# A change to a kernel

A Trainium2 kernel in raw Bass. Each change is traced through the code before it is run; then its result is given, and at the end why.

## The inputs

The reference program's inputs, by name, type and shape:

~~~text
L0_attn_x: float32 [4, 1024, 128]
L0_attn_wq: float32 [1024, 128]
L0_attn_wk: float32 [1024, 128]
L0_attn_wv: float32 [1024, 128]
L0_attn_wo: float32 [128, 1024]
L0_attn_q_norm_w: float32 [1024]
L0_attn_k_norm_w: float32 [1024]
L0_ffn_gamma: float32 [128]
L0_ffn_beta: float32 [128]
L0_ffn_Wg: float32 [8, 128]
L0_ffn_bg: float32 [8]
L0_ffn_W1: float32 [8, 512, 128]
L0_ffn_b1: float32 [8, 512]
L0_ffn_W2: float32 [8, 128, 512]
L0_ffn_b2: float32 [8, 128]
L0_c: float32 [4, 128]
L0_wmod: float32 [128, 768]
L1_attn_Wq: float32 [128, 128]
L1_attn_bq: float32 [128]
L1_attn_Wk: float32 [128, 128]
L1_attn_bk: float32 [128]
L1_attn_Wv: float32 [128, 128]
L1_attn_bv: float32 [128]
L1_attn_Wo: float32 [128, 128]
L1_attn_bo: float32 [128]
L1_ffn_ln1_weight: float32 [128]
L1_ffn_ln1_bias: float32 [128]
L1_ffn_ln2_weight: float32 [128]
L1_ffn_ln2_bias: float32 [128]
L1_ffn_qkv_weight: float32 [192, 128]
L1_ffn_proj_weight: float32 [128, 128]
L1_ffn_router_weight: float32 [8, 128]
L1_ffn_moe_w1: float32 [8, 128, 256]
L1_ffn_moe_w2: float32 [8, 256, 128]
L1_c: float32 [4, 128]
L1_wmod: float32 [128, 768]
~~~

## The kernel

This version passes the check below. Parts that the changes do not touch are left out, as marked.

~~~python
from contextlib import ExitStack
import numpy as np
import concourse.bass as bass
from concourse import mybir
F32 = mybir.dt.float32
BF16 = mybir.dt.bfloat16
F32R = mybir.dt.float32r
ALU = mybir.AluOpType
ACT = mybir.ActivationFunctionType
AX = mybir.AxisListType
P = 128
B, T, D = 4, 1024, 128
TPB = T // P
NT = B * TPB
CH = 512
NCH = B * T // CH
# ... lines 17 to 20 left out
PAIRS = H0 // 2
BLK = 64
NBLK = T // BLK
# ... lines 24 to 27 left out
H1, HD1 = 16, 8
QUADS = H1 // 4
KV2 = 4
QKV2 = H1 * HD1 + 2 * KV2 * HD1
Q_PART = (0, 0, 1, 1, 0, 2)
K_PART = (0, 1, 0, 1, 2, 0)
MROW = len(Q_PART) * HD1
KROWS = 96
# ... lines 36 to 41 left out
class Core:
# ... lines 43 to 48 left out
    def sems(self, ctx, prefix, *names):
        s = [self.nc.alloc_semaphore(f"{prefix}_{n}") for n in names]
        ctx.callback(self.clear, s)
        return s
    def clear(self, sems):
        self.nc.clear_and_free_semaphores(sems)
# ... lines 55 to 60 left out
def modulation_stage(nc, K, A):
    with ExitStack() as st:
# ... lines 63 to 75 left out
        (x_in, c_in, e_done, dve, cols_mm, rows_mm, rows_out) = K.sems(
            st, "mod", "x_in", "c_in", "exp", "dve", "cols_mm", "rows_mm", "rows_out")
        half = 3 * D
        with nc.Block() as block:
            @block.sync
            def _(sp):
                for i, (c, w) in enumerate((("L0_c", "L0_wmod"), ("L1_c", "L1_wmod"))):
                    sp.dma_start(cT[:, i, :], A[c]).then_inc(c_in, 16)
                    sp.dma_start(wmod[:, i, :], A[w]).then_inc(c_in, 16)
                sp.dma_start(K.x[:], A["L0_attn_x"].rearrange("b (t p) d -> p (b t) d", p=P)).then_inc(x_in, 16)
                sp.dma_start(K.ident[:], A["identity"]).then_inc(x_in, 16)
                sp.wait_ge(x_in, 32)
            @block.scalar
            def _(act):
                act.wait_ge(c_in, 64)
                nc.scalar.activation(ex[:], cT[:], ACT.Exp, scale=-1.0).then_inc(e_done, 1)
                act.wait_ge(cols_mm, 1)
                nc.scalar.copy(K.mod_cols[:], colp[:]).then_inc(e_done, 1)
            @block.vector
            def _(dve_):
# ... lines 96 to 120 left out
                for l in range(2):
                    for i, c in enumerate((GA, GB)):
# ... lines 123 to 132 left out
                for l in range(2):
                    for i, c in enumerate((GA, GB)):
# ... lines 135 to 152 left out
class Norm:
    def __init__(self, nc, K, name, src, hat, st):
        self.nc, self.K, self.src, self.hat = nc, K, src, hat
# ... lines 156 to 160 left out
        (self.st_done, self.mv_done, self.rs_done, self.hat_even, self.hat_odd, self.turned, self.turn_read) = K.sems(
            st, name, "stats", "meanvar", "rstd", "hat_even", "hat_odd", "turned", "turn_read")
    def statistics(self, dve, b):
        v = self.nc.vector
        for t in range(b * TPB, (b + 1) * TPB):
            v.bn_stats(self.stats[:, t, :], self.src[:, t, :]).then_inc(self.st_done, 1)
# ... lines 167 to 179 left out
    def normalised_even(self, act, b):
        act.wait_ge(self.rs_done, 4 * (b + 1))
        for t in range(b * TPB, (b + 1) * TPB, 2):
            self.nc.scalar.activation(self.hat[:, t, :], self.src[:, t, :], ACT.Identity, scale=self.rstd[:, t:t + 1],
                                      bias=self.shift[:, t:t + 1]).then_inc(self.hat_even, 1)
    def normalised_odd(self, dve, b):
        dve.wait_ge(self.rs_done, 4 * (b + 1))
        for t in range(b * TPB + 1, (b + 1) * TPB, 2):
            self.nc.vector.tensor_scalar(self.hat[:, t, :], self.src[:, t, :], self.rstd[:, t:t + 1],
                                         self.shift[:, t:t + 1], ALU.mult, ALU.add).then_inc(self.hat_odd, 1)
    def wait_normalised(self, eng, tiles):
        eng.wait_ge(self.hat_even, tiles // 2)
        eng.wait_ge(self.hat_odd, tiles // 2)
# ... lines 193 to 213 left out
            def _(dve):
                for b in range(B):
                    N.statistics(dve, b)
                for b in range(B):
                    N.normalised_odd(dve, b)
            @block.gpsimd
            def _(pool):
                for b in range(B):
                    N.deviation(pool, b)
            @block.tensor
            def _(pe):
                for b in range(B):
                    N.turn(pe, banks, b)
            @block.scalar
            def _(act):
                for b in range(B + 1):
                    if b < B:
                        N.normalised_even(act, b)
                    if b >= 1:
                        N.affine(act, banks, b - 1, K.mod_cols[:, layer, scale, b - 1:b],
                                 K.mod_cols[:, layer, shift, b - 1:b])
def double_norm_stage(nc, K, A, name, layer, scale, shift, arrays):
    with ExitStack() as st:
# ... lines 237 to 242 left out
        (aff_in, scaled, shifted) = K.sems(st, name, "affine_in", "scaled", "shifted")
        with nc.Block() as block:
            @block.sync
            def _(sp):
                for i, a in enumerate(arrays):
                    sp.dma_start(aff[:, i:i + 1], A[a].rearrange("(p a) -> p a", a=1)).then_inc(aff_in, 16)
                sp.wait_ge(aff_in, 32)
# ... lines 250 to 266 left out
            def _(pool):
                for b in range(B):
                    N1.deviation(pool, b)
                for b in range(B + 1):
                    if b < B:
                        pool.wait_ge(scaled, b + 1)
                        nc.gpsimd.tensor_tensor(K.nat[:, b * TPB:(b + 1) * TPB, :], hat[:, b * TPB:(b + 1) * TPB, :],
                                                bc(K.mod_rows[:, layer, b, shift, :], 1, TPB), ALU.add
                                                ).then_inc(shifted, 1)
                    if b >= 1:
                        N2.deviation(pool, b - 1)
            @block.tensor
            def _(pe):
                for b in range(B):
                    N2.turn(pe, banks, b)
            @block.scalar
            def _(act):
                act.wait_ge(aff_in, 32)
                for b in range(B):
                    N1.normalised_even(act, b)
                for b in range(B + 1):
                    if b < B:
                        N2.normalised_even(act, b)
                    if b >= 1:
                        N2.affine(act, banks, b - 1, aff[:, 0:1], aff[:, 1:2])
def last_norm_stage(nc, K, A, name, arrays):
    with ExitStack() as st:
# ... lines 294 to 297 left out
        (aff_in,) = K.sems(st, name + "w", "affine_in")
        with nc.Block() as block:
            @block.sync
            def _(sp):
                for i, a in enumerate(arrays):
                    sp.dma_start(aff[:, i:i + 1], A[a].rearrange("(p a) -> p a", a=1)).then_inc(aff_in, 16)
                sp.wait_ge(aff_in, 32)
            @block.vector
            def _(dve):
                for b in range(B):
                    N.statistics(dve, b)
                for b in range(B):
                    N.normalised_odd(dve, b)
            @block.gpsimd
            def _(pool):
                for b in range(B):
                    N.deviation(pool, b)
            @block.tensor
            def _(pe):
                for b in range(B):
                    N.turn(pe, banks, b)
            @block.scalar
            def _(act):
                act.wait_ge(aff_in, 32)
                for b in range(B + 1):
                    if b < B:
                        N.normalised_even(act, b)
                    if b >= 1:
                        N.affine(act, banks, b - 1, aff[:, 0:1], aff[:, 1:2])
def rms_stage(nc, K, A, st, hq, hk):
    with ExitStack() as s2:
# ... lines 329 to 338 left out
        rp = [K.sb(f"rrms_{part}", [U, CH], F32R, ctx=s2) for part in ("hi", "lo")]
# ... lines 340 to 343 left out
        (w_in, cst, g_mm, g_out, u_mm, z_done, s_mm, dve_s, root_done, b_mm, scaled) = K.sems(
            s2, "rms", "w_in", "const", "gram_mm", "gram_out", "u_mm", "z", "sum_mm", "dve", "root", "spread_mm",
            "scaled")
        with nc.Block() as block:
            @block.sync
            def _(sp):
                for i, w in enumerate(("L0_attn_wq", "L0_attn_wk")):
                    sp.dma_start(wn[:, i], A[w].rearrange("(c p) d -> p c d", p=P)).then_inc(w_in, 16)
            @block.gpsimd
            def _(pool):
                g = nc.gpsimd
                flat = mean[:].rearrange("p a b -> p (a b)")
                g.memset(flat, 0.0).then_inc(cst, 1)
                pool.wait_ge(cst, 1)
                g.memset(flat[:, ::U + 1], 1.0 / (H0 * HD0)).then_inc(cst, 1)
                g.tensor_copy(spread[:], bc(K.ident[0:U, 0:U], 2, P)).then_inc(cst, 1)
# ... lines 360 to 388 left out
            def _(act):
                act.wait_ge(g_mm, 1)
                nc.scalar.copy(gram[:], gp[:]).then_inc(g_out, 1)
                act.wait_ge(dve_s, 1)
                nc.scalar.activation(root[:], ms[:], ACT.Sqrt).then_inc(root_done, 1)
            @block.vector
            def _(dve):
                v = nc.vector
                for n, (c, i) in enumerate(units):
# ... lines 398 to 410 left out
                for n, (c, i) in enumerate(units):
# ... lines 412 to 414 left out
def window_attention_stage(nc, K, A):
    with ExitStack() as st:
        hq = K.sb("hq", [P, B * T], ctx=st)
        hk = K.sb("hk", [P, B * T], ctx=st)
# ... lines 419 to 425 left out
        qs = K.sb("qscale", [P, PAIRS], ctx=st)
        hb = K.nat[:, 0:TPB, :].rearrange("p t d -> p (t d)")
        qbd = K.sb("q_bd", [P, 2, NBLK, P], ctx=st)
        kk = K.sb("k_pad", [P, 2, BLK + T], ctx=st)
# ... lines 430 to 437 left out
        oT = K.sb("oT", [P, 2, T], ctx=st)
# ... lines 439 to 444 left out
        (w_in, qs_d, z_d) = K.sems(st, "win0", "w_in", "qscale", "zeros")
        with nc.Block() as block:
            @block.sync
            def _(sp):
                for dst, w in ((wq, "L0_attn_wqT"), (wk, "L0_attn_wkT"), (wv, "L0_attn_wvT")):
                    sp.dma_start(dst[:].rearrange("p c o -> p (c o)"), A[w]).then_inc(w_in, 16)
                sp.dma_start(wo[:], A["L0_attn_woT"].rearrange("(c p) d -> p c d", p=P)).then_inc(w_in, 16)
                sp.dma_start(nbias[:], A["neg_bias"]).then_inc(w_in, 16)
                sp.dma_start(qn[:, 0, :], A["L0_attn_q_norm_c"]).then_inc(w_in, 16)
                sp.dma_start(qn[:, 1, :], A["L0_attn_k_norm_c"]).then_inc(w_in, 16)
                sp.wait_ge(w_in, 7 * 16)
            @block.vector
            def _(dve):
                dve.wait_ge(w_in, 7 * 16)
                nc.vector.scalar_tensor_tensor(out=qs[:], in0=qn[:, 0, :], scalar=-HD0 ** -0.5, in1=qn[:, 1, :],
                                               op0=ALU.mult, op1=ALU.mult)
            @block.gpsimd
            def _(pool):
                nc.gpsimd.memset(qbd[:].rearrange("p a b c -> p (a b c)"), 0.0)
                nc.gpsimd.memset(kk[:, :, 0:BLK], 0.0)
                nc.gpsimd.memset(vs[0:BLK, :, 0, :], 0.0)
# ... lines 466 to 476 left out
        with nc.Fori(0, B) as b:
            with nc.Block() as block:
                @block.tensor
                def _(pe):
                    def project(n):
# ... lines 482 to 488 left out
                        tok = bass.ds(b * T + half * CH, CH)
                        if u < 4:
                            w, src = ((wq, hq), (wk, hk))[u // 2]
                            m = nc.tensor.matmul(pj[n % 2][:], w[:, h, :], src[:, tok], start=True, stop=True)
# ... lines 493 to 501 left out
                    for g in range(G + 4):
# ... lines 503 to 524 left out
                        if 3 <= g < G + 3:
# ... lines 526 to 533 left out
                            for i in range(4):
                                j = 4 * rr + i
                                src = (vs, vv)[j % 2][:, hh % 2, j // 2, :]
                                for a in range(2):
                                    m = nc.tensor.matmul(op[a * BLK:(a + 1) * BLK, i, :], src[:, a * HD0:(a + 1) * HD0],
# ... lines 539 to 549 left out
                def _(act):
                    def evacuate(n):
# ... lines 552 to 559 left out
                        if u < 2:
                            r = nc.scalar.activation(
                                qbd[0:BLK, h % 2, half * 8:half * 8 + 8, 0:BLK],
                                pj[n % 2][0:BLK, :].rearrange("p (j q) -> p j q", q=BLK), ACT.Copy, scale=qs[0:BLK, h:h + 1])
# ... lines 564 to 569 left out
                    nc.scalar.copy(hb, K.hT[:, bass.ds(b * T, T)]).then_inc(h_in, 1)
# ... lines 571 to 591 left out
                def _(dve):
                    v = nc.vector
                    def evacuate(n):
# ... lines 595 to 600 left out
                        v.tensor_scalar(qbd[BLK:P, h % 2, u * 8:u * 8 + 8, BLK:P],
                                        pj[n % 2][BLK:P, :].rearrange("p (j q) -> p j q", q=BLK),
                                        qs[BLK:P, h:h + 1], None, ALU.mult).then_inc(q_out, 1)
# ... lines 604 to 629 left out
                    for i in range(2):
                        v.tensor_tensor(tmp[:, i * CPT:(i + 1) * CPT, :], wp[i][:],
                                        bc(K.mod_rows[:, 0, bass.ds(b, 1), GA, :].rearrange("p a d -> p (a d)"), 1, CPT),
                                        ALU.mult).then_inc(xt, 1)
                    dve.wait_ge(xt, 2)
                    xs = K.x[:, bass.ds(b * TPB, TPB), :]
                    v.tensor_tensor(xs, xs, tmp, ALU.add)
                @block.gpsimd
                def _(pool):
                    for g in range(G):
                        pool.wait_ge(rsum, g + 1)
                        pb = pr[:, g % 4]
                        nc.gpsimd.tensor_tensor(pb, pb, bc(ri[:, g % 4, :], 2, P), ALU.mult).then_inc(normed, 1)
                @block.sync
                def _(sp):
                    for h in range(PAIRS):
                        sp.wait_ge(a_out, 6 * h + 6)
                        if h >= 2:
                            sp.wait_ge(pv_mm, GRP * (h - 1))
                        sp.dma_start(vs[BLK:P, h % 2], vv[0:BLK, h % 2]).then_inc(v_sh[h % 2], 16)
                        sp.dma_start(vs[0:BLK, h % 2, 1:TPB], vv[BLK:P, h % 2, 0:TPB - 1]).then_inc(v_sh[h % 2], 16)
                    sp.wait_ge(v_sh0, 16 * PAIRS)
                    sp.wait_ge(v_sh1, 16 * PAIRS)
            nc.all_engine_barrier(sems_to_clear=clear)
def routing_stage(nc, K, A, name, wgT, bias, b2, renormalise, M):
    with ExitStack() as st:
        wg = K.sb(name + "_wg", [P, E], ctx=st)
        bg = K.sb(name + "_bg", [P, E], ctx=st)
        b2f = K.sb(name + "_b2", [KROWS, D], ctx=st)
        b2r = K.sb(name + "_b2_rest", [KROWS, D], ctx=st)
        b2p = K.sb(name + "_b2_parts", [KROWS, 3, D], BF16, ctx=st)
# ... lines 661 to 674 left out
        sraw = K.sb(name + "_sraw", [KROWS, E * P], ctx=st)
# ... lines 676 to 678 left out
        (w_in, l_mm, dve, act_s, t_mm, t_out, b_mm, b_out, b2_in, b2_split) = K.sems(
            st, name, "w_in", "logits_mm", "dve", "act", "turned", "wT_out", "b2_mm", "b2_out", "b2_in",
            "b2_split")
        (s_in, hi_out, lo_out, zeroed, *m_in) = K.sems(
            st, name + "m", "sel_in", "hi_out", "lo_out", "zeroed", *(f"matrix_in{i}" for i in range(RAW)))
        matrices = [(w, part, e) for w, part in ((M.w1, M.w1_in), (M.w2, M.w2_in)) for e in range(E)]
        n_in = 2 + (bias is not None)
        n_chain = 11 + (bias is not None) + 4 * renormalise
        with nc.Block() as block:
            @block.sync
            def _(sp):
# ... lines 690 to 700 left out
                for i, (w, part, e) in enumerate(matrices):
                    if i >= RAW:
                        sp.wait_ge(lo_out, i - RAW + 1)
                    src = part[e] if part is M.w1_in else part[e].rearrange("(c p) d -> p c d", p=P)
                    dst = raw[:, i % RAW, :]
                    if part is M.w2_in:
                        dst = dst.rearrange("p (c d) -> p c d", d=D)
                    sp.dma_start(dst, src).then_inc(m_in[i % RAW], 16)
                sp.wait_ge(s_in, 16 * (1 + (M.b1_in is not None)))
            @block.gpsimd
            def _(pool):
                nc.gpsimd.memset(b2f[:], 0.0).then_inc(zeroed, 1)
                nc.gpsimd.memset(M.wT3[:], 0.0).then_inc(zeroed, 1)
                if b2 is not None:
                    pool.wait_ge(b2_in, 48)
                    split3(nc.gpsimd, pool, b2_split, 0, b2f[:], [b2p[:, j, :] for j in range(3)], b2r[:])
                for i, (w, part, e) in enumerate(matrices):
                    pool.wait_ge(hi_out, i + 1)
                    cs = slice(e * M.F, (e + 1) * M.F)
                    nc.gpsimd.tensor_tensor(w[1][:, cs], raw[:, i % RAW, :], w[0][:, cs].bitcast(F32),
                                            ALU.subtract).then_inc(lo_out, 1)
# ... lines 722 to 748 left out
            def _(act):
                act.wait_ge(dve, 2 + (bias is not None))
                nc.scalar.activation(ex[:], lg[:], ACT.Exp).then_inc(act_s, 1)
                for i, (w, part, e) in enumerate(matrices):
# ... lines 753 to 762 left out
            def _(dve_):
# ... lines 764 to 771 left out
                if bias is not None:
                    step(v.tensor_tensor(lg[:], lp[:], bc(bg[:], 1, NT), ALU.add))
                    src = lg
                else:
                    src = lp
                step(v.tensor_reduce(mx[:], src[:], AX.X, ALU.max))
                step(v.tensor_tensor(lg[:], src[:], bc(mx[:], 2, E), ALU.subtract))
# ... lines 779 to 810 left out
RAW = 4
class Experts:
    def __init__(self, K, A, name, F, w1, w2, b1, st):
        self.F, self.w1_in, self.w2_in, self.b1_in = F, w1, w2, b1
        self.w1 = [K.sb(f"{name}_w1{part}", [P, E * F], F32R, ctx=st) for part in ("hi", "lo")]
        self.w2 = [K.sb(f"{name}_w2{part}", [P, E * F], F32R, ctx=st) for part in ("hi", "lo")]
        self.b1 = K.sb(name + "_b1", [P, E * F // P], ctx=st)
        self.wT3 = K.sb(name + "_wT3", [KROWS, B * T], BF16, ctx=st)
        self.sel = K.sb(name + "_sel", [KROWS, E * P], BF16, ctx=st)
def expert_stage(nc, K, A, name, M, gelu, layer):
    F = M.F
    FC = F // P
    with ExitStack() as st:
        hs = [K.sb(f"{name}_h{part}", [P, 2, CH], F32R, ctx=st) for part in ("hi", "lo")]
        hf = K.sb(name + "_hid", [P, 3, CH], ctx=st)
        hid = [K.sb(f"{name}_hid_{part}", [P, 2, FC, CH], F32R, ctx=st) for part in ("hi", "lo")]
# ... lines 827 to 832 left out
        S = 2 * E
# ... lines 834 to 836 left out
        (hi0, lo0) = K.sems(st, name + "h", "h_hi", "h_lo")
        with nc.Block() as block:
            @block.scalar
            def _(act):
                nc.scalar.copy(hs[0][:, 0, :], K.hT[:, 0:CH]).then_inc(hi0, 1)
            @block.vector
            def _(dve):
                nc.vector.memset(K.hT[:, B * T:], 0.0)
                dve.wait_ge(hi0, 1)
                nc.vector.tensor_tensor(hs[1][:, 0, :], K.hT[:, 0:CH], hs[0][:, 0, :].bitcast(F32), ALU.subtract
                                        ).then_inc(lo0, 1)
        with nc.Fori(0, B) as b:
            def tokens(c):
                return K.hT[:, bass.ds(b * T + c * CH, CH)]
            def acc(c):
                return K.nat[:, bass.ds(b * TPB + c * CPT, CPT), :].rearrange("p t d -> p (t d)")
            with nc.Block() as block:
                @block.tensor
                def _(pe):
# ... lines 856 to 859 left out
                    for s in range(S + 1):
                        if s < S:
# ... lines 862 to 872 left out
                            nc.tensor.matmul(wp[:], M.sel[:, e * P:(e + 1) * P],
                                             M.wT3[:, bass.ds(b * T + c * CH, CH)], start=True, stop=True
# ... lines 875 to 886 left out
                def _(act):
                    for s in range(S):
# ... lines 889 to 901 left out
                        for i, split in enumerate(SPLITS):
                            if s == split:
                                nc.scalar.copy(hs[0][:, 1 - i, :], tokens(1 + i)).then_inc(h_hi, 1)
                @block.gpsimd
                def _(pool):
                    for k in range(S):
                        c, e = divmod(k, E)
                        if e:
                            pool.wait_ge(y_out, k + 1)
                            if e >= 2:
                                pool.wait_ge(y_sum, sums(k - 1))
                            nc.gpsimd.tensor_tensor(acc(c), acc(c), ym[:, k % 2, :], ALU.add).then_inc(y_sum, 1)
                @block.vector
                def _(dve):
# ... lines 916 to 924 left out
                    ts = bass.ds(b * TPB, TPB)
                    gate = K.mod_rows[:, layer, bass.ds(b, 1), GB, :].rearrange("p a d -> p (a d)")
# ... lines 927 to 931 left out
                    for s in range(S):
                        for f in range(FC):
                            n = s * FC + f
                            dve.wait_ge(g_out, n + 1)
                            if f == 0 and s >= 2:
                                dve.wait_ge(y_mm, s - 1)
                            v.tensor_copy(hid[0][:, s % 2, f, :], hf[:, n % 3, :]).then_inc(hid_hi, 1)
                            dve.wait_ge(hid_hi, n + 1)
                            v.tensor_tensor(hid[1][:, s % 2, f, :], hf[:, n % 3, :],
                                            hid[0][:, s % 2, f, :].bitcast(F32), ALU.subtract).then_inc(hid_lo, 1)
                        if s >= 1:
                            weigh(s - 1)
                        for i, split in enumerate(SPLITS):
                            if s == split:
                                dve.wait_ge(h_hi, i + 1)
                                v.tensor_tensor(hs[1][:, 1 - i, :], tokens(1 + i), hs[0][:, 1 - i, :].bitcast(F32),
                                                ALU.subtract).then_inc(h_lo, 1)
                    weigh(S - 1)
            nc.all_engine_barrier(sems_to_clear=clear)
        (gated, turned, added) = K.sems(st, name + "x", "gated", "turned", "added")
        with nc.Block() as block:
            @block.scalar
            def _(act):
                for c in range(NCH):
                    if c >= 2:
                        act.wait_ge(turned, c - 1)
                    nc.scalar.activation(ym[:, c % 2, :], K.nat[:, c * CPT:(c + 1) * CPT, :].rearrange("p t d -> p (t d)"),
                                         ACT.Identity, scale=K.mod_cols[:, layer, GB, c * CH // T:c * CH // T + 1]
                                         ).then_inc(gated, 1)
            @block.tensor
            def _(pe):
                for c in range(NCH):
                    pe.wait_ge(gated, c + 1)
                    if c >= 2:
                        pe.wait_ge(added, c - 1)
                    for t in range(CPT):
                        m = nc.tensor.transpose(yp[c % 2][:, t * P:(t + 1) * P], ym[:, c % 2, t * P:(t + 1) * P], K.ident[:])
                    m.then_inc(turned, 1)
            @block.vector
            def _(dve):
                for c in range(NCH):
                    dve.wait_ge(turned, c + 1)
                    h = K.x[:, c * CPT:(c + 1) * CPT, :]
                    nc.vector.tensor_tensor(h, h, yp[c % 2][:].rearrange("p (t d) -> p t d", d=D), ALU.add
                                            ).then_inc(added, 1)
def split3(v, eng, done, count, f, parts, r):
    v.tensor_copy(parts[0], f).then_inc(done, 1)
    eng.wait_ge(done, count + 1)
    v.tensor_tensor(r, f, parts[0], ALU.subtract).then_inc(done, 1)
    eng.wait_ge(done, count + 2)
    v.tensor_copy(parts[1], r).then_inc(done, 1)
# ... lines 983 to 989 stand in the diff
        bqs = K.sb("b1_qk_scaled", [P, 2], ctx=st)
        bv = K.sb("b1_v", [P, D], ctx=st)
        f = K.sb("qk_f", [P, 3, CH], ctx=st)
        r = K.sb("qk_r", [P, 2, CH], ctx=st)
        pa = K.sb("qk_parts", [P, 2, 3, CH], BF16, ctx=st)
        qp = [K.ps(f"qk_ps{i}", [P, CH], st) for i in range(2)]
        vp = [K.ps(f"v1_ps{i}", [P, CPT, D], st) for i in range(2)]
        (w_in, b_s, q_mm, f_out, split, q_stored, k_stored, v_mm, v_out) = K.sems(
            st, "qkv1", "w_in", "bias", "qk_mm", "qk_out", "split", "q_stored", "k_stored", "v_mm", "v_out")
# ... lines 999 to 1004 stand in the diff
                    sp.dma_start(w[:, i, :], A[n]).then_inc(w_in, 16)
                for i, n in enumerate(("L1_attn_bq", "L1_attn_bk")):
                    sp.dma_start(bqk[:, i:i + 1], A[n].rearrange("(p a) -> p a", a=1)).then_inc(w_in, 16)
                sp.dma_start(bv[:], A["L1_attn_bv"].partition_broadcast(P)).then_inc(w_in, 16)
                for n, (c, i) in enumerate(units):
                    sp.wait_ge(split, 4 * (n + 1))
                    sp.dma_start(parts_dram[i, :, :, c * CH:(c + 1) * CH].rearrange("a p t -> p a t"),
                                 pa[:, n % 2]).then_inc(stored[i], 16)
                    if c * CH >= (B - 1) * T:
                        sp.dma_start(parts_dram[i, :, :, c * CH + T:(c + 1) * CH + T].rearrange("a p t -> p a t"),
                                     pa[:, n % 2]).then_inc(stored[i], 16)
                for q in stored:
                    sp.wait_ge(q, 16 * (NCH + T // CH))
            @block.tensor
            def _(pe):
                pe.wait_ge(w_in, 16 * 6)
                for n, (c, i) in enumerate(units):
                    if n >= 2:
                        pe.wait_ge(f_out, n - 1)
                    nc.tensor.matmul(qp[n % 2][:], w[:, i, :], K.hT[:, c * CH:(c + 1) * CH],
                                     start=True, stop=True).then_inc(q_mm, 1)
                    if i == 1:
                        if c >= 2:
                            pe.wait_ge(v_out, c - 1)
                        for t in range(CPT):
                            m = nc.tensor.matmul(vp[c % 2][:, t, :], K.hT[:, c * CH + t * P:c * CH + (t + 1) * P],
                                                 w[:, 2, :], start=True, stop=True)
                        m.then_inc(v_mm, 1)
            @block.scalar
            def _(act):
                act.wait_ge(b_s, 1)
                for n, (c, i) in enumerate(units):
                    act.wait_ge(q_mm, n + 1)
                    if n >= 3:
                        act.wait_ge(split, 4 * (n - 2))
                    nc.scalar.activation(f[:, n % 3, :], qp[n % 2][:], ACT.Identity, bias=bqs[:, i:i + 1],
                                         scale=HD1 ** -0.5 if i == 0 else 1.0).then_inc(f_out, 1)
            @block.vector
            def _(dve):
                v = nc.vector
                dve.wait_ge(w_in, 16 * 6)
                v.tensor_copy(bqs[:, 1:2], bqk[:, 1:2])
                v.tensor_scalar(bqs[:, 0:1], bqk[:, 0:1], HD1 ** -0.5, None, ALU.mult).then_inc(b_s, 1)
                count = 0
                for n, (c, i) in enumerate(units):
                    dve.wait_ge(f_out, n + 1)
                    if n >= 2:
                        dve.wait_ge(stored[i], 16 * (c + max(0, c - (B - 1) * T // CH)))
                        dve.wait_ge(split, count)
                    count = split3(v, dve, split, count, f[:, n % 3, :], [pa[:, n % 2, j, :] for j in range(3)],
                                   r[:, n % 2, :])
                    if i == 1:
                        dve.wait_ge(v_mm, c + 1)
                        v.tensor_tensor(v_nat[:, c * CPT:(c + 1) * CPT, :], vp[c % 2][:], bc(bv[:], 1, CPT),
                                        ALU.add).then_inc(v_out, 1)
ATT_SEMS = ("loaded0", "loaded1", "loaded2", "loaded3", "m1_mm", "maxed", "m_turned", "m_neg", "m_split", "m_stored", "m_loaded",
            "s2_mm", "exp", "v_aug", "pv_mm", "o_out", "o_turned", "o_done", "o_rsum")
def full_attention_stage(nc, K, A):
    parts = nc.dram_tensor("qk_parts_dram", [2, 3, P, (B + 1) * T], BF16, kind="Internal").ap()
# ... lines 1064 to 1073 stand in the diff
        nm = K.sb("neg_max", [4 * TPB, P], ctx=st)
        nr = K.sb("neg_max_rest", [4 * TPB, P], ctx=st)
        mp = K.sb("neg_max_parts", [4 * TPB, 2, 3, P], BF16, ctx=st)
        ro = K.sb("o_rsum", [P, 2, CPT, 4], ctx=st)
        s1 = [K.ps(f"s1_ps{i}", [P, T], st) for i in range(2)]
# ... lines 1079 to 1092 stand in the diff
            h, qt = divmod(n, TPB)
            if k >= 2:
                pe.wait_ge(sm["maxed"], k - 1)
            for c in range(2):
                m = nc.tensor.matmul(s1[k % 2][:, c * CH:(c + 1) * CH], qs[0:KROWS, ring, h, qt * P:(qt + 1) * P],
                                     ks[0:KROWS, ring, h, c * CH:(c + 1) * CH], start=True, stop=True)
            m.then_inc(sm["m1_mm"], 1)
        def reduce_max(dve, sm, k, ring, n):
            dve.wait_ge(sm["m1_mm"], k + 1)
            nc.vector.tensor_reduce(mx[:, ring % 2, n:n + 1], s1[k % 2][:], AX.X, ALU.max).then_inc(sm["maxed"], 1)
        def turn_max(pe, sm, ring, units):
            pe.wait_ge(sm["maxed"], units)
            nc.tensor.transpose(mi[0:UNITS, 0, :], mx[:, ring % 2, :], K.ident[:]).then_inc(sm["m_turned"], 1)
        def negate_max(dve, sm, slot):
            dve.wait_ge(sm["m_turned"], slot + 1)
            if slot >= 1:
                dve.wait_ge(sm["m_split"], 4 * slot)
            nc.vector.tensor_scalar(nm[:], mi[0:UNITS, 0, :], -1.0, None, ALU.mult).then_inc(sm["m_neg"], 1)
        def split_max(pool, sm, ring, slot):
            pool.wait_ge(sm["m_neg"], slot + 1)
            if slot >= 2:
                pool.wait_ge(sm["m_stored"], 16 * (slot - 1))
            split3(nc.gpsimd, pool, sm["m_split"], 4 * slot, nm[:], [mp[:, ring % 2, j, :] for j in range(3)], nr[:])
        def move_max(sp, sm, ring, slot, units):
            sp.wait_ge(sm["m_split"], 4 * (slot + 1))
            if slot >= 1:
                sp.wait_ge(sm["m_loaded"], 16 * slot)
            sp.dma_start(mdram[ring % 2].rearrange("a (c q) -> c a q", q=P), mp[:, ring % 2]).then_inc(sm["m_stored"], 16)
            sp.wait_ge(sm["m_stored"], 16 * (slot + 1))
# ... lines 1122 to 1163 stand in the diff
                        negate_max(dve, sm0, 0)
        sm_list, clear = K.att_sems
        sm = dict(zip(ATT_SEMS, sm_list))
        STEPS = 2 * TPB
        REST = UNITS - LEAD
        def unit(s, u):
            return ((s + 1) % 4, u + LEAD) if u < REST else ((s + 2) % 4, u - REST)
        TURN_MAX = REST // 2
        TURN_OUT = 2
        with nc.Fori(0, B) as b:
            with nc.Block() as block:
                @block.sync
                def _(sp):
                    for s in range(QUADS):
                        if s >= 2:
                            sp.wait_ge(sm["s2_mm"], 4 * STEPS * (s - 1))
                        nq = s + 2
                        load(sp, sm[f"loaded{nq % 4}"], nq % 4, b + nq // 4, nq % 4)
                        move_max(sp, sm, (s + 1) % 4, s, UNITS * s + REST)
                    for n in range(QUADS):
                        sp.wait_ge(sm[f"loaded{n}"], LOADS)
                    sp.wait_ge(sm["m_loaded"], 16 * QUADS)
                @block.gpsimd
                def _(pool):
                    for s in range(QUADS):
                        if s >= 1:
                            split_max(pool, sm, s % 4, s - 1)
                        if s >= 2:
                            pool.wait_ge(sm["pv_mm"], STEPS * (s - 1))
                        nc.gpsimd.tensor_copy(
                            va[:, s % 2, :, :, 0:HD1],
                            v_nat[:, bass.ds(b * TPB, TPB), s * 32:(s + 1) * 32].rearrange("p t (h d) -> p t h d", d=HD1)
                        ).then_inc(sm["v_aug"], 1)
                    split_max(pool, sm, QUADS % 4, QUADS - 1)
                @block.tensor
                def _(pe):
                    def scores(k, h):
                        s, i = divmod(k, STEPS)
                        half, kt = divmod(i, TPB)
                        if i == 0 and s >= 1 and h == 0:
                            pe.wait_ge(sm["m_loaded"], 16 * s)
                        n = 4 * k + h
                        if n >= 2:
                            pe.wait_ge(sm["exp"], n - 1)
                        nc.tensor.matmul(s2[n % 2][:], ks[0:KROWS, s, h, kt * P:(kt + 1) * P],
                                         qs[0:KROWS, s, h, half * CH:(half + 1) * CH],
                                         start=True, stop=True).then_inc(sm["s2_mm"], 1)
                    def product(k):
                        s, i = divmod(k, STEPS)
                        kt = i % TPB
                        if i == 0:
                            pe.wait_ge(sm["v_aug"], s + 1)
# ... lines 1216 to 1218 left out
                        for h in range(4):
                            m = nc.tensor.matmul(op[32 * h:32 * h + 32, :], va[:, s % 2, kt, h, :], pr[:, k % 2, h, :],
# ... lines 1221 to 1231 left out
                    for k in range(STEPS * QUADS):
# ... lines 1233 to 1239 left out
                        if i == TURN_MAX:
                            pe.wait_ge(sm[f"loaded{(s + 2) % 4}"], LOADS)
# ... lines 1242 to 1268 left out
                def _(dve):
                    v = nc.vector
                    def divide(m):
# ... lines 1272 to 1274 left out
                        v.reciprocal(ro[:, m % 2], heads[:, :, :, HD1]).then_inc(sm["o_rsum"], 1)
                        dve.wait_ge(sm["o_rsum"], m + 1)
                        v.tensor_tensor(
                            K.nat[:, bass.ds(b * TPB + half * CPT, CPT), s * 32:(s + 1) * 32]
                            .rearrange("p t (h d) -> p t h d", d=HD1),
                            heads[:, :, :, 0:HD1], bc(ro[:, m % 2], 3, HD1), ALU.mult).then_inc(sm["o_done"], 1)
                    for s in range(QUADS):
                        for u in range(UNITS):
                            ring, n = unit(s, u)
                            if n == 0 and s >= 1:
                                dve.wait_ge(sm["m_turned"], s)
                            reduce_max(dve, sm, UNITS * s + u, ring, n)
# ... lines 1287 to 1293 left out
def project_stage(nc, K, name, src, w_in_ap, bias):
    with ExitStack() as st:
# ... lines 1296 to 1301 left out
        (w_in, turned, t_out, y_mm, y_out, y_b) = K.sems(
            st, name, "w_in", "turned", "turned_out", "y_mm", "y_out", "y_biased")
        n_in = 1 + (bias is not None)
        with nc.Block() as block:
            @block.sync
            def _(sp):
                sp.dma_start(w[:], w_in_ap).then_inc(w_in, 16)
                if bias is not None:
                    sp.dma_start(br[:], bias.partition_broadcast(P)).then_inc(w_in, 16)
                sp.wait_ge(w_in, 16 * n_in)
            @block.tensor
            def _(pe):
                pe.wait_ge(w_in, 16 * n_in)
                for c in range(NCH + 1):
                    if c < NCH:
                        if c >= 4:
                            pe.wait_ge(t_out, c - 3)
                        for t in range(CPT):
                            m = nc.tensor.transpose(tp[c % 4][:, t, :], src[:, c * CPT + t, :], K.ident[:])
# ... lines 1321 to 1331 left out
            def _(act):
                for c in range(NCH):
                    act.wait_ge(turned, c + 1)
                    nc.scalar.copy(aT[:, c, :], tp[c % 4][:].rearrange("p t d -> p (t d)")).then_inc(t_out, 1)
# ... lines 1336 to 1355 left out
def cross_attention_stage(nc, K, A, attended):
    QW, KW = H1 * HD1, KV2 * HD1
# ... lines 1358 to 1360 left out
    M = TPB * KV2
    R = H1 // KV2
    with ExitStack() as st:
# ... lines 1364 to 1372 left out
        (w_in, mm, qkv_out, pdone, sdone, smx, exped, nrm, pv, summed) = K.sems(
            st, "cross", "w_in", "qkv_mm", "qkv_out", "product", "score", "softmax", "exp", "norm", "pv", "summed")
        with nc.Block() as block:
            @block.sync
            def _(sp):
                sp.dma_start(w[:], A["L1_ffn_qkvT"]).then_inc(w_in, 16)
                sp.wait_ge(w_in, 16)
            @block.tensor
            def _(pe):
                pe.wait_ge(w_in, 16)
                for n in range(NT // 2):
                    if n >= 4:
                        pe.wait_ge(qkv_out, n - 3)
                    for i in range(2):
                        t = 2 * n + i
                        m = nc.tensor.matmul(yp[n % 4][:, i * QKV2:(i + 1) * QKV2], K.hT[:, t * P:(t + 1) * P], w[:],
                                             start=True, stop=True)
                    m.then_inc(mm, 1)
            @block.scalar
            def _(act):
                for n in range(NT // 2):
                    act.wait_ge(mm, n + 1)
                    y = yp[n % 4][:, 0:2 * QKV2].rearrange("p (t c) -> p t c", t=2)
                    t2 = slice(2 * n, 2 * n + 2)
                    nc.scalar.copy(q[:, t2, :], y[:, :, 0:QW])
                    nc.scalar.copy(k[:, t2, :], y[:, :, QW:QW + KW])
                    nc.scalar.copy(vv[:, t2, :], y[:, :, QW + KW:QKV2]).then_inc(qkv_out, 1)
                act.wait_ge(smx, 2 * NP)
                nc.scalar.activation(sc[:], sc[:], ACT.Exp, scale=HD1 ** -0.5).then_inc(exped, 1)
            def grouped(ap):
                return ap.rearrange("p t (g r d) -> p (t g) r d", r=R, d=HD1)
            def shared(ap):
                return bc(ap.rearrange("p t (g d) -> p (t g) d", d=HD1), 2, R)
# ... lines 1406 to 1408 left out
            def _(dve):
                v = nc.vector
                for n, (s, t) in enumerate(pairs):
# ... lines 1412 to 1417 left out
                    v.tensor_reduce(sc[:, n, :], pd[:, n % 2].rearrange("p t (h d) -> p (t h) d", d=HD1), AX.X,
# ... lines 1419 to 1430 left out
                for n, (s, t) in enumerate(pairs):
# ... lines 1432 to 1448 left out
                for n, (s, t) in enumerate(pairs):
# ... lines 1450 to 1452 left out
                for n, (s, t) in enumerate(pairs):
                    weight = bc(sc[:, n, :].rearrange("p (m r) -> p m r", r=R), 3, HD1)
# ... lines 1455 to 1461 left out
            def _(pool):
                done = 0
                for n, (s, t) in enumerate(pairs):
                    if t:
                        pool.wait_ge(pv, n + 1)
                        if t >= 2:
                            pool.wait_ge(summed, done)
                        o = attended[:, tiles(s), :]
                        nc.gpsimd.tensor_tensor(o, o, pd[:, n % 2], ALU.add).then_inc(summed, 1)
                        done += 1
def output_stage(nc, K, out):
    with ExitStack() as st:
        (stored,) = K.sems(st, "out", "stored")
        with nc.Block() as block:
            @block.sync
            def _(sp):
                sp.dma_start(out.rearrange("b (t p) d -> p (b t) d", p=P), K.x[:]).then_inc(stored, 16)
                sp.wait_ge(stored, 16)
def build(nc, A, out, stages=99):
    with ExitStack() as ctx:
        K = Core(nc, ctx)
        K.win_sems = K.loop_sems(
            "win", "h_in", "proj_mm", "act_out", "q_out", "v_shift_even", "v_shift_odd", "score_mm", "biased", "exp",
            "rsum", "normed", "turned", "probsT_out", "pv_mm", "o_out", "wo_mm", "x_tmp")
        K.moe_sems = K.loop_sems("moe", "h_hi", "h_lo", "hidden_mm", "gelu", "hidden_hi", "hidden_lo", "weights_mm", "weights_out",
                                  "y_mm", "y_weighed", "y_summed", "x_out")
        K.att_sems = K.loop_sems("att1", *ATT_SEMS)
        K.x = K.sb("x", [P, NT, D])
        K.nat = K.sb("nat", [P, NT, D])
        K.hT = K.sb("hT", [P, B * T + CH])
        K.w = K.sb("expert_w", [P, NT, E])
        K.mod_cols = K.sb("mod_cols", [P, 2, 6, B])
        K.mod_rows = K.sb("mod_rows", [P, 2, B, 6, D])
        K.ident = K.sb("ident", [P, P])
        K.neghalf = K.sb("neghalf", [P, NT])
# ... lines 1497 to 1500 left out
        if stages >= 2:
            double_norm_stage(nc, K, A, "n0b", 0, CB, SB, ("L0_ffn_gamma", "L0_ffn_beta"))
            with ExitStack() as st:
                M = Experts(K, A, "moe0", F0, A["L0_ffn_W1T"], A["L0_ffn_W2T"], A["L0_ffn_b1c"], st)
# ... lines 1505 to 1510 left out
        if stages >= 4:
# ... lines 1512 to 1517 left out
            with ExitStack() as st:
                M = Experts(K, A, "moe1", F1, A["L1_ffn_moe_w1"], A["L1_ffn_moe_w2"], None, st)
# ... lines 1520 to 1522 left out
def constants():
# ... lines 1524 to 1533 left out
    select = np.zeros((KROWS, E, P), np.float32)
    for row in range(3 * E):
        select[row, row % E, :] = 1.0
    return {"identity": np.eye(P, dtype=np.float32), "neg_bias": neg.reshape(P, PAIRS, 2, P),
            "lower": np.ascontiguousarray(lower), "select": select.reshape(KROWS, E * P)}
# ... lines 1539 to 1547 left out
def kernel(**inputs):
# ... lines 1549 to 1552 left out
    data = {n: _np.asarray(inputs[n]) for n in AS_IS}
    for n, of in TURNED.items():
        data[n] = _np.swapaxes(_np.asarray(inputs[of]), -1, -2)
    data["L0_ffn_b1c"] = _np.asarray(inputs["L0_ffn_b1"]).reshape(E * F0 // P, P).T
    for n in "qk":
        data[f"L0_attn_{n}_norm_c"] = _np.asarray(inputs[f"L0_attn_{n}_norm_w"]).reshape(PAIRS, P).T
    data.update(constants())
    nc = _bacc.Bacc("TRN2", target_bir_lowering=False, num_devices=1)
    arrays, A = {}, {}
# ... lines 1562 to 1564 left out
        A[n] = nc.dram_tensor(f"in_{n}", a.shape, _mybir.dt.from_np(a.dtype), kind="ExternalInput").ap()
    out = nc.dram_tensor("out_x", (B, T, D), F32, kind="ExternalOutput").ap()
# ... lines 1567 to 1569 left out
~~~

## The check

Each version is built for the chip and then run in the instruction-level simulator with its race detector on. The run must end, and the outputs must be finite and agree with the reference within bounds. A version can fail by a data race, a semaphore race, a deadlock, NaN or inf, wrong values, a read of memory that it has not written, or a refusal by the build. The simulator fills memory that was never written with NaN and refuses most reads of bytes that still belong to an earlier tile.

## Change 1, to the kernel above

~~~diff
--- before.py
+++ after.py
@@ -983,7 +983,7 @@
     eng.wait_ge(done, count + 3)
     v.tensor_tensor(parts[2], r, parts[1], ALU.subtract).then_inc(done, 1)
     return count + 4
-def qkv1_stage(nc, K, A, v_nat, parts_dram):
+def qkv1_stage(nc, K, A, v_nat, parts_dram, set_up, first_loads):
     with ExitStack() as st:
         w = K.sb("w1_qkvT", [P, 3, D], ctx=st)
         bqk = K.sb("b1_qk", [P, 2], ctx=st)
@@ -999,6 +999,14 @@
         stored = (q_stored, k_stored)
         units = [(c, i) for c in range(NCH) for i in range(2)]
         with nc.Block() as block:
+            @block.gpsimd
+            def _(pool):
+                set_up(pool)
+                chunks = T // CH
+                pool.wait_ge(split, 4 * (2 * chunks + 2))
+                for q in stored:
+                    pool.wait_ge(q, 16 * chunks)
+                first_loads(pool)
             @block.sync
             def _(sp):
                 for i, n in enumerate(("L1_attn_WqT", "L1_attn_WkT", "L1_attn_WvT")):
@@ -1064,10 +1072,34 @@
     mdram = nc.dram_tensor("neg_max_dram", [2, 3, 4 * TPB * P], BF16, kind="Internal").ap()
     with ExitStack() as st:
         v_nat = K.sb("v_nat", [P, NT, D], ctx=st)
-        qkv1_stage(nc, K, A, v_nat, parts)
         qs = K.sb("q_stack", [P, 4, 4, T], BF16, ctx=st)
         ks = K.sb("k_stack", [P, 4, 4, T], BF16, ctx=st)
         va = K.sb("v_aug", [P, 2, TPB, 4, 32], ctx=st)
+        (ops_set,) = K.sems(st, "att1z", "operands_set")
+        flat = "p a h t -> p (a h t)"
+        def load(eng, sem, ring, batch, quad):
+            for i, (dst, order) in enumerate(((qs, Q_PART), (ks, K_PART))):
+                for slot, part in enumerate(order):
+                    src = parts[i, part, quad * 32:(quad + 1) * 32, bass.ds(batch * T, T)]
+                    eng.dma_start(dst[slot * HD1:(slot + 1) * HD1, ring], src.rearrange("(h d) t -> d h t", d=HD1)
+                                  ).then_inc(sem, 16)
+            eng.dma_start(qs[MROW:MROW + 3, ring], ks[KROWS - 3:KROWS, ring]).then_inc(sem, 16)
+        LOADS = 16 * (2 * len(Q_PART) + 1)
+        def set_up(pool):
+            g = nc.gpsimd
+            fills = ((qs[0:KROWS].rearrange(flat).bitcast(F32), 0.0), (ks[64:KROWS].rearrange(flat).bitcast(F32), 0.0),
+                     (ks[32:64].rearrange(flat), 1.0), (va[:].rearrange("p a t h c -> p (a t h c)"), 0.0),
+                     (va[:, :, :, :, HD1:HD1 + 1].rearrange("p a t h c -> p (a t h) c"), 1.0))
+            for n, (dst, value) in enumerate(fills):
+                g.memset(dst, value).then_inc(ops_set, 1)
+                pool.wait_ge(ops_set, n + 1)
+        sm0 = dict(zip(ATT_SEMS, K.sems(st, "att1p", *ATT_SEMS)))
+        def first_loads(pool):
+            for n in range(2):
+                load(pool, sm0[f"loaded{n}"], n, 0, n)
+            for n in range(2):
+                pool.wait_ge(sm0[f"loaded{n}"], LOADS)
+        qkv1_stage(nc, K, A, v_nat, parts, set_up, first_loads)
         pr = K.sb("probs1", [P, 2, 4, CH], ctx=st)
         osb = K.sb("o_sb", [P, 2, CH], ctx=st)
         mx = K.sb("q_max", [P, 2, 4 * TPB], ctx=st)
@@ -1079,14 +1111,6 @@
         s2 = [K.ps(f"s2_ps{i}", [P, CH], st) for i in range(2)]
         op = K.ps("o1_ps", [P, CH], st)
         mi = K.ps("misc_ps", [P, CPT, P], st)
-        def load(sp, sem, ring, batch, quad):
-            for i, (dst, order) in enumerate(((qs, Q_PART), (ks, K_PART))):
-                for slot, part in enumerate(order):
-                    src = parts[i, part, quad * 32:(quad + 1) * 32, bass.ds(batch * T, T)]
-                    sp.dma_start(dst[slot * HD1:(slot + 1) * HD1, ring], src.rearrange("(h d) t -> d h t", d=HD1)
-                                 ).then_inc(sem, 16)
-            sp.dma_start(qs[MROW:MROW + 3, ring], ks[KROWS - 3:KROWS, ring]).then_inc(sem, 16)
-        LOADS = 16 * (2 * len(Q_PART) + 1)
         UNITS = 4 * TPB
         LEAD = 8
         def first_pass(pe, sm, k, ring, n):
@@ -1122,42 +1146,23 @@
             sp.wait_ge(sm["maxed"], units)
             sp.dma_start(qs[MROW:MROW + 3, ring], mdram[ring % 2].rearrange("a (h t) -> a h t", h=4)
                          ).then_inc(sm["m_loaded"], 16)
-        (zeros, ones_set) = K.sems(st, "att1z", "zeros", "ones")
-        flat = "p a h t -> p (a h t)"
-        sm0 = dict(zip(ATT_SEMS, K.sems(st, "att1p", *ATT_SEMS)))
         ahead = [(0, n) for n in range(UNITS)] + [(1, n) for n in range(LEAD)]
         with nc.Block() as block:
             @block.gpsimd
             def _(pool):
-                g = nc.gpsimd
-                g.memset(ks[32:64].rearrange(flat), 1.0).then_inc(ones_set, 1)
-                pool.wait_ge(ones_set, 1)
-                g.memset(va[:].rearrange("p a t h c -> p (a t h c)"), 0.0).then_inc(ones_set, 1)
-                pool.wait_ge(ones_set, 2)
-                g.memset(va[:, :, :, :, HD1:HD1 + 1].rearrange("p a t h c -> p (a t h) c"), 1.0).then_inc(ones_set, 1)
                 split_max(pool, sm0, 0, 0)
             @block.sync
             def _(sp):
-                sp.wait_ge(zeros, 2)
-                sp.wait_ge(ones_set, 1)
-                for n in range(2):
-                    load(sp, sm0[f"loaded{n}"], n, 0, n)
-                for n in range(2):
-                    sp.wait_ge(sm0[f"loaded{n}"], LOADS)
                 move_max(sp, sm0, 0, 0, UNITS)
                 sp.wait_ge(sm0["m_loaded"], 16)
             @block.tensor
             def _(pe):
                 for k, (ring, n) in enumerate(ahead):
-                    if n == 0:
-                        pe.wait_ge(sm0[f"loaded{ring}"], LOADS)
                     first_pass(pe, sm0, k, ring, n)
                     if k == UNITS + 1:
                         turn_max(pe, sm0, 0, UNITS)
             @block.vector
             def _(dve):
-                nc.vector.memset(qs[0:KROWS].rearrange(flat).bitcast(F32), 0.0).then_inc(zeros, 1)
-                nc.vector.memset(ks[64:KROWS].rearrange(flat).bitcast(F32), 0.0).then_inc(zeros, 1)
                 for k, (ring, n) in enumerate(ahead):
                     reduce_max(dve, sm0, k, ring, n)
                     if k == UNITS:
~~~

### Trace

1. The diff, hunk by hunk.
- Hunk 1: `qkv1_stage` takes `set_up` and `first_loads`.
- Hunk 2: a new GpSimd stream in the qkv1 block: `set_up(pool)`, waits on `split`, `q_stored`, `k_stored`, then `first_loads(pool)`.
- Hunk 3: `qs`, `ks`, `va` are allocated before `qkv1_stage`; new semaphore `ops_set`; `load`, `LOADS`, `sm0` move up; five memsets go into `set_up`; `first_loads` issues the DMAs from GpSimd.
- Hunk 4: the old `load` and `LOADS` go.
- Hunk 5: `zeros` and `ones_set` go, with the GpSimd and VectorE memsets, the SP loads, and the TensorE wait on `loaded{ring}`.

2. Space. `qs` and `ks` are 4·4·1024·2 = 32768 bytes each, `va` is 2·8·4·32·4 = 8192. These 73728 bytes are now live during `qkv1_stage`, which holds `w` 1536, `f` 6144, `r` 4096, `pa` 6144, `bv` 512 and two small bias tiles, about 18.5 KiB. `K.x`, `K.nat`, `v_nat` add 49152, `K.hT` 18432, `K.mod_rows` 24576. The printed total is about 180 KiB, over 20 KiB under the roughly 208 KiB usable. The later phase holds the same 73728 bytes with `pr` (16384) and `osb` (4096), more than the qkv1 tiles, so the new peak stays below the old one. No PSUM tile moves.

3. The memsets. The two zero fills move from VectorE to GpSimd, on SBUF, start partitions 0 and 64, as fp32 views. They touch no PSUM. Each is followed by `pool.wait_ge(ops_set, n + 1)`, so fill 4 (`va` zero) completes before fill 5 (ones in column `HD1`), and all five before the loads. No other engine in this block touches `qs`, `ks`, `va`. `ks[0:32]` is not filled, but slots 0 to 3 of `load` write rows 0 to 31 for the ring; rows 32 to 47 are ones, overwritten by slots 4 and 5; rows 48 to 63 stay ones; 64 to 95 zeros. The last DMA of `load` reads `ks[93:96, ring]`, written by fill 2, and writes `qs[48:51, ring]`, after fill 1. Both are ordered by `ops_set`.

4. The DMAs from GpSimd. bf16 to bf16, no cast, no transpose; each source `d h t` has 8·4 runs of 1024 contiguous elements. 13 DMAs at 16 give `LOADS` = 208, and `pool.wait_ge(sm0[f"loaded{n}"], LOADS)` waits for the full total of each semaphore. Slots write disjoint partition rows. These are legal software-queue copies.

5. What the loads read. `parts[i, part, quad*32:..., 0:1024]`, that is chunks c = 0 and 1 of both i, stored by units n = 0, 1, 2, 3. `T // CH` = 2, so `chunks` = 2. The double store applies only for c ≥ 6 and lands in columns from 4096 on, outside batch 0. The new waits are `split` ≥ 4·(4+2) = 24 and `q_stored`, `k_stored` ≥ 32.

6. Does `split` ≥ 24 hold a clean meaning? VectorE alone increments it, by 1, four per unit; 24 is reached when unit n = 5 ends its `split3`. The value is reachable (16 units give 64), and no unit before 5 depends on GpSimd, so no cycle forms.

7. What does VectorE know at that point? `dve.wait_ge(stored[i], 16 * (c + max(0, c - 6)))` for n ≥ 2:
- n = 2 (c = 1, q): `q_stored` ≥ 16. n = 3: `k_stored` ≥ 16.
- n = 4 (c = 2, q): `q_stored` ≥ 32. n = 5 (c = 2, k): `k_stored` ≥ 32.
At VectorE's wait for n = 4, SP has issued only q stores 0 and 1: store 2 waits for `sp.wait_ge(split, 4 * (n + 1))` = 20, which n = 4 itself produces afterwards. So 32 there means both stores landed. The same holds for k at n = 5, with store 2 behind `split` ≥ 24. GpSimd's wait on `split` ≥ 24 therefore follows, through VectorE's increments, the completion of all four stores that the loads read. The DRAM read-after-write is ordered.

8. Can different increments meet `pool.wait_ge(q, 16 * chunks)`? The Trainium skill, "DMA: Bandwidth & Descriptors", warns that with two DMAs in flight on one semaphore a later DMA's early increments can fill the count for an earlier one. When GpSimd reaches the wait, q store 2 may be issued (SP passed `split` ≥ 20) and k store 2 too (SP passes `split` ≥ 24 on the same increment). The count may read anything from 32 to 48 or beyond. For a mixed count to satisfy the wait, store 2's increments would have to arrive before store 1 is complete. Store 2 for q is issued after `split` ≥ 20, which follows VectorE's wait on `q_stored` ≥ 32, which only stores 0 and 1 can fill. Store 1 for q is issued after `split` ≥ 12, which follows VectorE's wait on ≥ 16. The increments are thus ordered store by store, and the first 32 always come from stores 0 and 1; k runs the same chain at 8, 16, 24. The wait is already met by step 7 before GpSimd evaluates it, which is what the extra `+ 2` provides. Without it the wait would be unordered with nothing worse; with it the wait is redundant and safe.

9. A correction to the last sentence of step 8: only the printed version matters, and in it the wait comes after `split` ≥ 24, with 32 reached by stores 0 and 1 on every schedule.

10. Neighbours of the loads. Later stores (c ≥ 2) write columns from 1024 on in `parts`; the loads read columns 0 to 1023. The byte ranges are disjoint per row. No write of `parts` overlaps the reads.

11. Removed waits. Gone are `sp.wait_ge(zeros, 2)`, `ones_set`, SP's and TensorE's waits on `loaded{ring}`. `first_pass` now reads `qs[0:96, ring]` and `ks[0:96, ring]` with no wait in its own block. GpSimd ends the qkv1 block only after both loads reach 208. Between the two blocks stand the end of the qkv1 block and `clear_and_free_semaphores` of its semaphores. The order rests on the block boundary joining all engines; the body of `clear` beyond line 54 is left out. The printed code needs that join for its own data: the removed SP loads read k store columns with only SP's waits, and `K.hT` is read in `qkv1_stage` with no wait on its writer. With the join, GpSimd's final wait covers TensorE's first read.

12. Semaphore lifetime. `ops_set` and `sm0` are allocated on the outer `st` before `qkv1_stage` and live through the next block; the count falls by one (`zeros`, `ones` replaced by `ops_set`), though 20 are now live beside qkv1's nine. The clear of `split` and `stored` follows GpSimd's waits, which precede its last wait. `split_max(pool, sm0, 0, 0)` still waits on `m_neg` ≥ 1, and `move_max` still waits on `maxed` before overwriting `qs[48:51, 0]`.

13. Weighing. Space fits, operands are legal, every loaded byte has an ordered writer. The riskiest new access is GpSimd's read of `parts` while later stores still increment `q_stored` and `k_stored`; `pool.wait_ge(split, 4 * (2 * chunks + 2))` closes it through VectorE's waits at n = 4 and 5. The residual risk is the detector flagging the wait at 32 as a semaphore race. The forecast is a pass.

Verdict before the run: it passes the check (chance of passing: 77 in 100).

### Result

The version passed the check.

## Why change 1 passed

A near version failed with a data race:

~~~text
RaceCondition: Serialization hazard (Pool instruction with Q7 core 4 writing SBUF partitions 64-79 then Pool instruction with Q7 core 0 writing SBUF partitions 64-79): the earlier instruction is Pool instruction #286 and engine Pool is only synchronized with Pool instructions through #285 when the current instruction issues; two Q7 cores both reading, or both writing, the same 16 SBUF partitions at the same time can corrupt data and hang the Pool engine (seen on trn2 hardware). Make the Pool engine wait for the earlier instruction's completion before it issues the current one.
Earlier instruction:
[cut]
~~~

From that version to this one:

~~~diff
--- before.py
+++ after.py
@@ -1088,10 +1088,10 @@
         def set_up(pool):
             g = nc.gpsimd
-            g.memset(qs[0:KROWS].rearrange(flat).bitcast(F32), 0.0).then_inc(ops_set, 1)
-            g.memset(ks[64:KROWS].rearrange(flat).bitcast(F32), 0.0).then_inc(ops_set, 1)
-            g.memset(ks[32:64].rearrange(flat), 1.0).then_inc(ops_set, 1)
-            g.memset(va[:].rearrange("p a t h c -> p (a t h c)"), 0.0).then_inc(ops_set, 1)
-            pool.wait_ge(ops_set, 4)
-            g.memset(va[:, :, :, :, HD1:HD1 + 1].rearrange("p a t h c -> p (a t h) c"), 1.0).then_inc(ops_set, 1)
+            fills = ((qs[0:KROWS].rearrange(flat).bitcast(F32), 0.0), (ks[64:KROWS].rearrange(flat).bitcast(F32), 0.0),
+                     (ks[32:64].rearrange(flat), 1.0), (va[:].rearrange("p a t h c -> p (a t h c)"), 0.0),
+                     (va[:, :, :, :, HD1:HD1 + 1].rearrange("p a t h c -> p (a t h) c"), 1.0))
+            for n, (dst, value) in enumerate(fills):
+                g.memset(dst, value).then_inc(ops_set, 1)
+                pool.wait_ge(ops_set, n + 1)
         sm0 = dict(zip(ATT_SEMS, K.sems(st, "att1p", *ATT_SEMS)))
         def first_loads(pool):
~~~

The weakest place is `set_up`, where five GpSimd memsets run in a row on operands with different start partitions. In a Pool compute instruction the Q7 cores are counted from the operand's start partition. The fill of `qs[0:KROWS]` starts at 0, so core 4 writes partitions 64-79. The fill of `ks[64:KROWS]` starts at 64, so core 0 writes partitions 64-79. The message names core 4 first and core 0 second, an order that no other pair of the fills gives, so #286 is the `qs` fill and the current instruction the `ks[64:KROWS]` fill.

The rule comes from the message: two Q7 cores writing the same 16 partitions at once can corrupt data and hang the engine. It speaks of partitions, and here the two tensors differ. The Trainium skill, "GPSIMD Engine Reference", states that consecutive Pool instructions are no barrier between cores.

The near version issued four fills before `pool.wait_ge(ops_set, 4)`. This version puts `pool.wait_ge(ops_set, n + 1)` after every fill, so each completes before the next issues. In the original kernel the two zero fills ran on VectorE, and `pool.wait_ge(ones_set, 1)` separated the `ks[32:64]` fill from the `va` fill.

The second risk is the early read of `parts`. `split` reaching 24 follows VectorE's waits for 32 on `q_stored` and `k_stored`.

On a chip. No chip run of this version is shown, and a pass in the simulator leaves that open.

The trace in hindsight. The trace cited the deciding line without its reason. Step 3 quoted `pool.wait_ge(ops_set, n + 1)` for the `va` overlap and the loads, and never tested cores against start partitions 0 and 64. Step 13 ranked the `parts` read riskiest instead.

Step 8: "k runs the same chain at 8, 16, 24" holds for the issue of k stores 0, 1, 2. Its "unordered with nothing worse" is not run, and step 9 withdrew it. Step 11: "the removed SP loads read k store columns with only SP's waits" is no evidence for the boundary: SP issued those loads itself, after its own `sp.wait_ge(q, 16 * (NCH + T // CH))` on both store semaphores, so they needed no join. The read of `K.hT` with no wait on its writer does support it. Step 2's "about 18.5 KiB" is 18448 bytes, about 18.0 KiB; the total of about 180 KiB stands.

Step 11 rested on left-out lines for the block join. The result settles, for the simulator, that join and the wait at 32.

To carry over. When fills or copies move to GpSimd, compare the start partition of each Pool instruction with those of the earlier ones whose completion Pool has not waited for, counting cores from each start. Where different cores would write the same 16 partitions, even in different tensors, check for a wait on the earlier instruction's completion.
